# A change to a kernel

A Trainium2 kernel in Tile for eight cores. Each change is traced through the code before it is run; then its result is given, and at the end why.

## The inputs

From the reference program:

~~~python
kernel_name = 'mk_perceiver_d1_seqx_r4_cfb34f'
~~~

The reference program's inputs, by name, type and shape, before any split over the cores:

~~~text
x: bfloat16 [8, 64, 256]
ctx_1024: bfloat16 [8, 1601, 256]
L0_xattn_W_kv: bfloat16 [256, 512]
L0_xattn_W_q: bfloat16 [256, 256]
L0_xattn_W_proj: bfloat16 [256, 256]
L0_xattn_b_proj: bfloat16 [256]
L0_attn_Wq: bfloat16 [256, 256]
L0_attn_bq: bfloat16 [256]
L0_attn_Wk: bfloat16 [256, 256]
L0_attn_bk: bfloat16 [256]
L0_attn_Wv: bfloat16 [256, 256]
L0_attn_bv: bfloat16 [256]
L0_attn_Wo: bfloat16 [256, 256]
L0_attn_bo: bfloat16 [256]
L0_attn_layerscale: bfloat16 [256]
L0_ffn_Wg: bfloat16 [256, 1]
L0_ffn_Wq: bfloat16 [256, 256]
L0_ffn_Wk: bfloat16 [256, 256]
L0_ffn_Wv: bfloat16 [256, 256]
L0_ffn_Wo: bfloat16 [256, 256]
~~~

## The kernel

This version passes the check below.

~~~python
from contextlib import ExitStack
from concourse import bass, mybir
F32 = mybir.dt.float32
BF16 = mybir.dt.bfloat16
ALU = mybir.AluOpType
ACTF = mybir.ActivationFunctionType
AX = mybir.AxisListType
D = 256
NQ = 64
NT = 13
LAST = 65
EPS = 1e-5
CHUNKS = [(256, 512), (512, 1024), (1024, 1600)]
def input_shard_spec():
    every = ("core_a", "core_b", "hbm")
    return {"x": (every, None, None), "ctx_1024": (every, None, None)}
def kernel(tc, ins, outs):
    nc = tc.nc
    out = outs[0]
    V, S, P, T = nc.vector, nc.scalar, nc.gpsimd, nc.tensor
    with ExitStack() as es:
        cp = es.enter_context(tc.sbuf_pool(name="const", bufs=1))
        wp = es.enter_context(tc.sbuf_pool(name="work", bufs=2))
        ps_o = es.enter_context(tc.psum_pool(name="ps_o", bufs=1))
        ms = es.enter_context(ExitStack())
        ms.enter_context(tc.manual_schedule(engines={V.engine, S.engine, T.engine, P.engine, nc.sync.engine}))
        def load(eng, name, shape, src, dtype=BF16):
            t = cp.tile(shape, dtype, name=name)
            eng.dma_start(out=t[:], in_=src)
            return t
        def wload(eng, key, cols=256):
            return load(eng, "w_" + key, [128, 2, cols], ins[key][:, :].rearrange("(k p) f -> p k f", p=128))
        def col(eng, key):
            src = ins[key]
            src = src[:, :].rearrange("f o -> (f o)") if len(src.shape) == 2 else src[:]
            return load(eng, "c_" + key, [128, 2], src.rearrange("(k p) -> p k", p=128))
        cen = cp.tile([128, 2, D], BF16, name="cen")
        ident = cp.tile([128, 128], BF16, name="ident")
        zt = cp.tile([128, 512], BF16, name="zt")
        hm = cp.tile([128, 2, 4], F32, name="hm")
        on256 = cp.tile([128, 128], BF16, name="on256")
        ones = cp.tile([128, 128], BF16, name="ones")
        vaug = cp.tile([128, NT, 8, 33], BF16, name="vaug")
        V.memset(zt[:], 0.0)
        V.memset(cen[:], -1.0 / 256)
        V.memset(ident[:], 0.0)
        sy = nc.sync
        ctxT = cp.tile([128, 2, NT * 128], BF16, name="ctxT")
        xT = cp.tile([128, 2, NQ], BF16, name="xT")
        wkv = cp.tile([128, 2, 512], BF16, name="wkv")
        kvsrc = ins["L0_xattn_W_kv"][:, :].rearrange("(k p) f -> p k f", p=128)
        ctx0 = ins["ctx_1024"]
        sy.dma_start_transpose(out=xT[:], in_=ins["x"][0, :, :])
        c0 = load(S, "c0", [128, 2, D], ctx0[0, 0:256, :].rearrange("(t p) f -> p t f", p=128))
        P.dma_start(out=wkv[:, :, 0:256], in_=kvsrc[:, :, 0:256])
        wq = wload(S, "L0_xattn_W_q")
        S.preload_act_table_set("natural_log_exp_and_others")
        S.dma_start(out=wkv[:, :, 256:512], in_=kvsrc[:, :, 256:512])
        for i, (lo, hi) in enumerate(CHUNKS):
            sy.dma_start_transpose(out=ctxT[:, :, lo:hi], in_=ctx0[0, lo:hi, :])
        sy.dma_start(out=ctxT[:, :, 1600], in_=ctx0[0, 1600, :].rearrange("(k p) -> p k", p=128))
        craw = cp.tile([128, 6, D], BF16, name="craw")
        sy.dma_start_transpose(out=craw[:, 0:2, :], in_=ins["L0_attn_Wq"][:, :])
        sy.dma_start_transpose(out=craw[:, 2:4, :], in_=ins["L0_attn_Wk"][:, :])
        woT = cp.tile([128, 2, D], BF16, name="woT")
        sy.dma_start_transpose(out=woT[:], in_=ins["L0_attn_Wo"][:, :])
        lsrow = ins["L0_attn_layerscale"][:].rearrange("(o f) -> o f", o=1)
        lsb = load(sy, "lsb", [128, D], lsrow.broadcast_to([128, D]))
        bvc = col(sy, "L0_attn_bv")
        sy.dma_start(out=craw[:, 4:6, :], in_=ins["L0_xattn_W_proj"][:, :].rearrange("(k p) f -> p k f", p=128))
        wproj = craw[:, 4:6, :]
        x_sb = cp.tile([128, D], BF16, name="x_sb")
        V.memset(x_sb[NQ:128, :], 0.0)
        rows = cp.tile([128, D], BF16, name="rows")
        V.memset(rows[:], 0.0)
        for i, key in enumerate(("L0_xattn_b_proj", "L0_attn_bq", "L0_attn_bk", "L0_attn_bo")):
            sy.dma_start(out=rows[i : i + 1, :], in_=ins[key][:].rearrange("(o f) -> o f", o=1))
        rscale = cp.tile([4, D], BF16, name="rscale")
        V.memset(rscale[:], 1.0)
        sy.dma_start(out=rscale[3:4, :], in_=lsrow)
        wgc = col(sy, "L0_ffn_Wg")
        sy.dma_start(out=x_sb[0:NQ, :], in_=ins["x"][0, :, :])
        bvB = cp.tile([128, 2, 128], BF16, name="bvB")
        awv = wload(sy, "L0_attn_Wv")
        fwq = wload(sy, "L0_ffn_Wq")
        fwk = wload(sy, "L0_ffn_Wk")
        fwv = wload(sy, "L0_ffn_Wv")
        fwo = wload(sy, "L0_ffn_Wo")
        V.memset(hm[:], 0.25)
        V.memset(on256[:], 1.0 / 256)
        V.memset(ones[:], 1.0)
        V.memset(vaug[:, :, :, 32:33], 1.0)
        P.affine_select(out=cen[:], in_=cen[:], pattern=[[128, 2], [-1, D]], compare_op=ALU.not_equal, fill=255.0 / 256, base=0, channel_multiplier=1)
        P.affine_select(out=ident[:], in_=ident[:], pattern=[[-1, 128]], compare_op=ALU.not_equal, fill=1.0, base=0, channel_multiplier=1)
        P.affine_select(out=hm[:], in_=hm[:], pattern=[[-64, 2], [-16, 4]], compare_op=ALU.is_ge, fill=0.0, base=0, channel_multiplier=1)
        P.affine_select(out=hm[:], in_=hm[:], pattern=[[64, 2], [16, 4]], compare_op=ALU.is_ge, fill=0.0, base=15, channel_multiplier=-1)
        hm4 = cp.tile([128, 4], F32, name="hm4")
        P.tensor_tensor(out=hm4[:], in0=hm[:, 0, :], in1=hm[:, 1, :], op=ALU.add)
        hmq = cp.tile([128, 4, NQ], BF16, name="hmq")
        V.tensor_copy(out=hmq[:], in_=hm4[:].unsqueeze(2).broadcast_to([128, 4, NQ]))
        hm2 = cp.tile([128, 2], F32, name="hm2")
        P.tensor_tensor(out=hm2[:], in0=hm4[:, 0:2], in1=hm4[:, 2:4], op=ALU.add)
        hm2q = cp.tile([128, 2, NQ], BF16, name="hm2q")
        P.tensor_copy(out=hm2q[:], in_=hm2[:].unsqueeze(2).broadcast_to([128, 2, NQ]))
        main = ExitStack()
        ps_w = main.enter_context(tc.psum_pool(name="ps_w", bufs=3))
        ps_s = main.enter_context(tc.psum_pool(name="ps_s", bufs=2))
        warm = ps_s.tile([128, 1024], F32, name="warm", tag="sp")
        def spin(n):
            for i in range(n):
                T.matmul(warm[:, (i % 2) * 512 : (i % 2) * 512 + 512], lhsT=zt[:, 0:128], rhs=zt[:], start=True, stop=True)
        spin(5)
        kt = cp.tile([128, 2, NT * 128], BF16, name="kt")
        po = ps_o.tile([128, 8, 33], F32, name="po", tag="po")
        qbd = cp.tile([128, 2, 4, NQ], BF16, name="qbd")
        def rows_of(t):
            return LAST if t == 12 else 128
        def kproj(t, eng=None, two=True, between=None):
            n = 256 if two else rows_of(t)
            kp = ps_w.tile([128, 2, 256], F32, name="kp", tag="w")
            for h in range(2):
                for k in range(2):
                    T.matmul(kp[:, h, :n], lhsT=wkv[:, k, h * 128 : (h + 1) * 128], rhs=ctxT[:, k, t * 128 : t * 128 + n], start=k == 0, stop=k == 1)
                if between is not None and h == 0:
                    between()
            (eng or V.tensor_copy)(out=kt[:, :, t * 128 : t * 128 + n], in_=kp[:, :, :n])
        def vproj(tt):
            vp = ps_w.tile([128, 2, 256], F32, name="vp", tag="w")
            for i, t in enumerate(tt):
                n = rows_of(t)
                for k in range(2):
                    T.matmul(vp[:n, i, :], lhsT=ctxT[:, k, t * 128 : t * 128 + n], rhs=wkv[:, k, 256:512], start=k == 0, stop=k == 1)
            for i, t in enumerate(tt):
                n = rows_of(t)
                V.tensor_copy(
                    out=vaug[:n, t, :, 0:32].rearrange("p h (j d) -> p h j d", j=2),
                    in_=vp[:n, i, :].rearrange("p (j h d) -> p h j d", j=2, h=8),
                )
        def scores(t):
            n = rows_of(t)
            sp = ps_s.tile([128, 1024], F32, name="sp", tag="sp")
            for h in range(2):
                for r in range(2):
                    sl = slice(64 * r, 64 * r + 64)
                    T.matmul(
                        sp[:n, r * 512 : (r + 1) * 512].rearrange("p (i h q) -> p h i q", i=4, h=2)[:, h],
                        lhsT=kt[sl, h, t * 128 : t * 128 + n],
                        rhs=qbd[sl, h, :, :],
                        start=True,
                        stop=True,
                        tile_position=(64 * r, 0),
                        skip_group_check=True,
                    )
            pt = wp.tile([128, 8, 2, NQ], BF16, name="pt", bufs=10)
            S.activation(out=pt[:n].rearrange("p a h q -> p (a h q)"), in_=sp[:n, :], func=ACTF.Exp)
            return pt
        def av(t, pt):
            n = rows_of(t)
            for p in range(8):
                T.matmul(po[:, p, :], lhsT=pt[:n, p, :, :].rearrange("p a b -> p (a b)"), rhs=vaug[:n, t, p, :], start=False, stop=t == NT - 1 and p == 7, skip_group_check=True)
        xcp = ps_w.tile([128, 2, NQ], F32, name="xcp", tag="w")
        for e in range(2):
            for k in range(2):
                T.matmul(xcp[:, e, :], lhsT=cen[:, k, e * 128 : (e + 1) * 128], rhs=xT[:, k, :], start=k == 0, stop=k == 1)
        c0p = ps_s.tile([128, 2, 8, 128], BF16, name="c0p", tag="sp")
        for t in range(2):
            for k in range(2):
                T.transpose(out=c0p[:, t, k, :], in_=c0[:, t, k * 128 : (k + 1) * 128], identity=ident[:])
        xsq = wp.tile([128, 2, NQ], BF16, name="xsq")
        S.activation(out=xsq[:], in_=xcp[:], func=ACTF.Square)
        xcb0 = wp.tile([128, 2, NQ], BF16, name="xcb0")
        V.tensor_copy(out=xcb0[:], in_=xcp[:])
        S.copy(out=ctxT[:, :, 0:128], in_=c0p[:, 0, 0:2, :])
        V.tensor_copy(out=ctxT[:, :, 128:256], in_=c0p[:, 1, 0:2, :])
        var0 = ps_w.tile([128, NQ], F32, name="var0", tag="w")
        for k in range(2):
            T.matmul(var0[:], lhsT=on256[:], rhs=xsq[:, k, :], start=k == 0, stop=k == 1)
        T.matmul(po[:].rearrange("p a b -> p (a b)"), lhsT=zt[:, 0:128], rhs=zt[:, 0:264], start=True, stop=False, skip_group_check=True)
        ln0 = wp.tile([128, NQ], F32, name="ln0")
        S.activation(out=ln0[:], in_=var0[:], func=ACTF.Ln, bias=EPS)
        rb0 = wp.tile([128, NQ], F32, name="rb0")
        S.activation(out=rb0[:], in_=ln0[:], func=ACTF.Exp, scale=-0.5)
        qps = ps_w.tile([128, 2, NQ], F32, name="qps", tag="w")
        def queries():
            for h in range(2):
                for k in range(2):
                    T.matmul(qps[:, h, :], lhsT=wq[:, k, h * 128 : (h + 1) * 128], rhs=xcb0[:, k, :], start=k == 0, stop=k == 1)
        queries()
        kproj(0, S.copy, False)
        kproj(1, S.copy, False)
        qn0 = wp.tile([128, 2, NQ], BF16, name="qn0")
        V.tensor_tensor(out=qn0[:], in0=qps[:], in1=rb0[:].unsqueeze(1).broadcast_to([128, 2, NQ]), op=ALU.mult)
        for h in range(2):
            V.tensor_tensor(out=qbd[:, h], in0=qn0[:, h].unsqueeze(1).broadcast_to([128, 4, NQ]), in1=hmq[:], op=ALU.mult)
        wov = cp.tile([128, 2, D], BF16, name="wov")
        bvo = cp.tile([128, D], BF16, name="bvo")
        vo = cp.tile([128, D], BF16, name="vo")
        voc = cp.tile([128, D], BF16, name="voc")
        aTT = cp.tile([128, 128], BF16, name="aTT")
        aT = cp.tile([128, 2, 128], BF16, name="aT")
        onT = cp.tile([128, 3, NQ], BF16, name="onT")
        ks = cp.tile([128, 3, NQ], BF16, name="ks")
        kn = cp.tile([128, 3, NQ], BF16, name="kn")
        for t_ in (bvo, vo, voc, aTT, aT, onT, ks, kn):
            P.memset(t_[:], 0.0)
        ident2 = cp.tile([128, NQ], F32, name="ident2")
        P.tensor_tensor(out=ident2[:], in0=ident[:, 0:NQ], in1=ident[:, NQ:128], op=ALU.add)
        tri = cp.tile([128, NQ], F32, name="tri")
        P.memset(tri[:], 1e-30)
        for g in range(2):
            sl = slice(64 * g, 64 * g + 64)
            P.affine_select(out=tri[sl], in_=tri[sl], pattern=[[-1, NQ]], compare_op=ALU.is_gt, fill=0.0, base=0, channel_multiplier=1)
        def fused(ps_u):
            pp = ps_u.tile([128, 2, D], F32, name="wov_ps", tag="u4")
            for d in range(2):
                for k in range(2):
                    T.matmul(pp[:, d, :], lhsT=awv[:, k, d * 128 : (d + 1) * 128], rhs=wols[:, k, :], start=k == 0, stop=k == 1)
            return pp
        def fused_bias():
            pb = ps_o.tile([128, D], F32, name="bvo_ps", tag="po")
            for k in range(2):
                T.matmul(pb[:], lhsT=bvB[:, k, :], rhs=wols[:, k, :], start=k == 0, stop=k == 1)
            return pb
        rowc = cp.tile([128, D], BF16, name="rowc")
        P.memset(rowc[:], 0.0)
        rowqk = cp.tile([128, 2, D], BF16, name="rowqk")
        P.memset(rowqk[:], 0.0)
        std = cp.tile([128, 128], BF16, name="std")
        P.memset(std[:], 0.0)
        sqa = cp.tile([128, 3, NQ], BF16, name="sqa")
        P.memset(sqa[:], 0.0)
        sqe = cp.tile([128, 3, NQ], BF16, name="sqe")
        sel = cp.tile([128, 4, 128], BF16, name="sel")
        P.tensor_copy(out=sel[:], in_=ident[:, 0:4].unsqueeze(2).broadcast_to([128, 4, 128]))
        cw = cp.tile([128, 6, D], BF16, name="cw")
        csum = cp.tile([128, 6], F32, name="csum")
        def centre(i):
            sl = slice(2 * i, 2 * i + 2)
            if i == 0:
                half = cp.tile([128, 2, 128], F32, name="half")
                P.tensor_tensor(out=half[:], in0=craw[:, sl, 0:128], in1=craw[:, sl, 128:256], op=ALU.add)
                w = 64
                while w:
                    P.tensor_tensor(out=half[:, :, 0:w], in0=half[:, :, 0:w], in1=half[:, :, w : 2 * w], op=ALU.add)
                    w //= 2
                P.tensor_scalar(out=csum[:, sl], in0=half[:, :, 0], scalar1=-1.0 / 256, scalar2=0.0, op0=ALU.mult, op1=ALU.add)
                P.tensor_tensor(out=cw[:, sl, :], in0=craw[:, sl, :], in1=csum[:, sl].unsqueeze(2).broadcast_to([128, 2, D]), op=ALU.add)
                return
            V.reduce_sum(out=csum[:, sl], in_=craw[:, sl, :], axis=AX.X)
            V.tensor_scalar(out=csum[:, sl], in0=csum[:, sl], scalar1=-1.0 / 256, scalar2=None, op0=ALU.mult)
            P.tensor_tensor(out=cw[:, sl, :], in0=craw[:, sl, :], in1=csum[:, sl].unsqueeze(2).broadcast_to([128, 2, D]), op=ALU.add)
        def centre_rows():
            rsum = cp.tile([4, 1], F32, name="rsum")
            V.reduce_sum(out=rsum[:], in_=rows[0:4, :], axis=AX.X)
            V.tensor_scalar(out=rsum[:], in0=rsum[:], scalar1=-1.0 / 256, scalar2=None, op0=ALU.mult)
            P.tensor_tensor(out=rowc[0:4, :], in0=rows[0:4, :], in1=rsum[:].broadcast_to([4, D]), op=ALU.add)
        wqT, wkT, wprc = cw[:, 0:2, :], cw[:, 2:4, :], cw[:, 4:6, :]
        centre(0)
        wols = cp.tile([128, 2, D], BF16, name="wols")
        P.tensor_tensor(out=wols[:], in0=woT[:], in1=lsb[:].unsqueeze(1).broadcast_to([128, 2, D]), op=ALU.mult)
        wgB = cp.tile([128, 2, 128], BF16, name="wgB")
        P.tensor_copy(out=bvB[:], in_=bvc[:].unsqueeze(2).broadcast_to([128, 2, 128]))
        P.tensor_copy(out=wgB[:], in_=wgc[:].unsqueeze(2).broadcast_to([128, 2, 128]))
        pts = {}
        def sc_(*tt):
            for t in tt:
                pts[t] = scores(t)
        def av_(t):
            av(t, pts.pop(t))
        kproj(2, None, False)
        sc_(0, 1)
        kproj(3, None, False)
        vproj([0, 1])
        sc_(2)
        kproj(4)
        vproj([2, 3])
        av_(0)
        sc_(3, 4)
        kproj(6)
        vproj([4, 5])
        av_(1)
        sc_(5, 6)
        kproj(8)
        vproj([6, 7])
        av_(2)
        P.tensor_tensor(out=rows[0:4, :], in0=rows[0:4, :], in1=rscale[:], op=ALU.mult)
        sc_(7, 8)
        kproj(10)
        centre(1)
        kproj(12, None, False)
        vproj([8, 9])
        centre_rows()
        sc_(9, 10)
        vproj([10, 11])
        vproj([12])
        centre(2)
        av_(3)
        for i in range(2):
            P.tensor_scalar(out=rowqk[0:4, i, :], in0=rowc[0:4, :], scalar1=ident[0:4, 1 + i : 2 + i], scalar2=0.0, op0=ALU.mult, op1=ALU.add)
        every = cp.tile([NQ, 8, D], BF16, name="every")
        parts = [slice(0, 24), slice(24, 64)]
        gather = ExitStack()
        cc = gather.enter_context(tc.collective(replica_groups=[list(range(8))], shared_outs=[every[sl] for sl in parts], sems=2))
        sc_(11, 12)
        for t in range(4, 12):
            av_(t)
        main.close()
        av_(12)
        mine = cp.tile([NQ, D], BF16, name="mine")
        okc = cp.tile([128, 2], BF16, name="okc")
        okn = cp.tile([1, 1], mybir.dt.int32, name="okn")
        def within(l, i):
            cl = wp.tile([128, 8], F32, name="cl")
            V.tensor_scalar(out=cl[:], in0=l, scalar1=1e-18, scalar2=1e18, op0=ALU.max, op1=ALU.min)
            V.scalar_tensor_tensor(out=cl[:], in0=cl[:], scalar=1.0, in1=l, op0=ALU.mult, op1=ALU.is_equal, accum_out=okc[:, i : i + 1])
        def finish(slow, po):
            pools = ExitStack()
            ps_t = pools.enter_context(tc.psum_pool(name="ps_t", bufs=1, reuse_waits="tile"))
            xtok = ps_t.tile([128, D], F32, name="xtok")
            xct_bank = ps_t.tile([128, 512], F32, name="xct_bank")
            xct = xct_bank[:, 0 : 2 * NQ].rearrange("p (a b) -> p a b", a=2)
            def idle(bank, n):
                if not slow:
                    for i in range(n):
                        T.matmul(bank, lhsT=zt[:, 0:128], rhs=zt[:, 0 : bank.shape[1]], start=True, stop=True, skip_group_check=True)
            xct_f = xct[:].rearrange("p a b -> p (a b)")
            early = ExitStack()
            ps_u = early.enter_context(tc.psum_pool(name="ps_u", bufs=1, reuse_waits="tile"))
            def add(o, lhsT, rhs, start=False):
                T.matmul(o, lhsT=lhsT, rhs=rhs, start=start, stop=False, skip_group_check=True)
            def bias(i):
                add(xtok[:], sel[:, i, :], rows[:])
                for e in range(2):
                    add(xct[:, e, :], rowc[:, e * 128 : (e + 1) * 128], sel[:, i, 0:NQ])
            add(xtok[:], ident[:], x_sb[:], start=True)
            add(xct_f, zt[:, 0:128], zt[:, 0:128], start=True)
            for e in range(2):
                for k in range(2):
                    add(xct[:, e, :], cen[:, k, e * 128 : (e + 1) * 128], xT[:, k, :])
            bias(0)
            bias(3)
            ri = wp.tile([128, 8], F32, name="ri")
            on = wp.tile([128, 8, 16], BF16, name="on")
            V.reciprocal(out=ri[:], in_=po[:, :, 32])
            for j in range(2):
                sl = slice(64 * j, 64 * j + 64)
                V.tensor_tensor(out=on[sl], in0=po[sl, :, 16 * j : 16 * j + 16], in1=ri[sl, :].unsqueeze(2).broadcast_to([64, 8, 16]), op=ALU.mult)
            tp = ps_u.tile([128, 128], BF16, name="onT_ps", tag="u1")
            T.transpose(out=tp[:], in_=on[:].rearrange("p a b -> p (a b)"), identity=ident[:])
            V.tensor_copy(out=onT[:, 0:2, :].rearrange("p a b -> p (a b)"), in_=tp[:])
            if not slow:
                within(po[:, :, 32], 0)
                wov_ps = fused(ps_u)
            for e in range(2):
                for j in range(2):
                    add(xct[:, e, :], wprc[:, j, e * 128 : (e + 1) * 128], onT[:, j, :])
            if not slow:
                bvo_ps = fused_bias()
            S.activation(out=sqa[:, 0:2, :], in_=xct[:], func=ACTF.Square)
            V.tensor_copy(out=aT[:, :, 0:NQ], in_=xct[:])
            P.tensor_scalar(out=sqe[:], in0=sqa[:], scalar1=EPS, scalar2=0.0, op0=ALU.mult, op1=ALU.add)
            flat = lambda ap: ap.rearrange("p a b -> p (a b)")
            var = ps_u.tile([128, NQ + 1], F32, name="var_a", tag="u1")
            for k in range(2):
                T.matmul(var[:, 0:NQ], lhsT=on256[:], rhs=sqa[:, k, :], start=k == 0, stop=k == 1)
            for k in range(2):
                T.matmul(var[:, NQ : NQ + 1], lhsT=flat(sqa[:, k : k + 2, :]), rhs=on256[:, 0:1], start=k == 0, stop=k == 1)
            us = []
            for i, w in enumerate((wqT, wkT)):
                u = ps_u.tile([128, 2 * NQ], F32, name="u%d" % i, tag="u%d" % (2 + i))
                for e in range(2):
                    for k in range(2):
                        T.matmul(u[:, e * NQ : (e + 1) * NQ], lhsT=w[:, k, e * 128 : (e + 1) * 128], rhs=aT[:, k, 0:NQ], start=e + k == 0, stop=False, skip_group_check=True)
                us.append(u)
            lnv = wp.tile([128, NQ + 1], F32, name="lnv")
            S.activation(out=lnv[:], in_=var[:], func=ACTF.Ln, bias=EPS)
            S.activation(out=std[:, 0:NQ], in_=lnv[:, 0:NQ], func=ACTF.Exp, scale=0.5)
            rca = wp.tile([128, 1], F32, name="rca")
            S.activation(out=rca[:], in_=lnv[:, NQ : NQ + 1], func=ACTF.Exp, scale=-0.5)
            for i, u in enumerate(us):
                for e in range(2):
                    T.matmul(u[:, e * NQ : (e + 1) * NQ], lhsT=rowqk[:, i, e * 128 : (e + 1) * 128], rhs=std[:, 0:NQ], start=False, stop=True, skip_group_check=True)
            if not slow:
                V.tensor_copy(out=wov[:], in_=wov_ps[:])
                V.tensor_copy(out=bvo[0:1, :], in_=bvo_ps[0:1, :])
            uq, uk = us
            qs, qn = [wp.tile([128, 2 * NQ], BF16, name=nm) for nm in ("aq", "aqs")]
            S.activation(out=qn[:], in_=uq[:], func=ACTF.Square)
            S.activation(out=flat(kn[:, 0:2, :]), in_=uk[:], func=ACTF.Square)
            V.tensor_copy(out=qs[:], in_=uq[:])
            V.tensor_copy(out=flat(ks[:, 0:2, :]), in_=uk[:])
            nrm = ps_u.tile([128, NQ + 1], F32, name="nrm", tag="u0")
            for e in range(2):
                T.matmul(nrm[:, 0:NQ], lhsT=on256[:], rhs=sqe[:, e, :], start=e == 0, stop=False)
            for e in range(2):
                T.matmul(nrm[:, 0:NQ], lhsT=on256[:], rhs=qn[:, e * NQ : (e + 1) * NQ], start=False, stop=e == 1)
            for e in range(2):
                T.matmul(nrm[:, NQ : NQ + 1], lhsT=flat(sqe[:, e : e + 2, :]), rhs=on256[:, 0:1], start=e == 0, stop=False)
            for e in range(2):
                T.matmul(nrm[:, NQ : NQ + 1], lhsT=flat(kn[:, e : e + 2, :]), rhs=on256[:, 0:1], start=False, stop=e == 1)
            vo_ps = ps_o.tile([128, D], F32, name="vo_ps", tag="po")
            T.matmul(vo_ps[:], lhsT=std[:], rhs=bvo[:], start=True, stop=False)
            for k in range(2):
                T.matmul(vo_ps[:], lhsT=aT[:, k, :], rhs=wov[:, k, :], start=False, stop=k == 1)
            sc = ps_u.tile([128, NQ], F32, name="sc", tag="u1")
            for e in range(2):
                T.matmul(sc[:], lhsT=flat(ks[:, e : e + 2, :]), rhs=qs[:, e * NQ : (e + 1) * NQ], start=e == 0, stop=e == 1)
            for j in range(2):
                add(xtok[:], onT[:, j : j + 2, :].rearrange("p a b -> p (a b)"), wproj[:, j, :])
            if not slow:
                spare = ps_u.tile([128, 512], F32, name="spare", tag="u4")
                idle(spare[:], 4)
            lnr = wp.tile([NQ, NQ + 1], F32, name="lnr")
            S.activation(out=lnr[:], in_=nrm[0:NQ, :], func=ACTF.Ln, bias=EPS * EPS)
            rr = wp.tile([NQ, NQ + 1], F32, name="rr")
            S.activation(out=rr[:], in_=lnr[:], func=ACTF.Exp, scale=-0.5)
            vos = wp.tile([NQ, 1], F32, name="vos")
            S.activation(out=vo[0:NQ, :], in_=vo_ps[0:NQ, :], func=ACTF.Copy, scale=rca[0:NQ, :], accum_out=vos[:])
            z = wp.tile([NQ, NQ], F32, name="z")
            V.scalar_tensor_tensor(out=z[:], in0=sc[0:NQ, :], scalar=rr[:, NQ : NQ + 1], in1=rr[:, 0:NQ], op0=ALU.mult, op1=ALU.mult)
            V.tensor_scalar(out=vos[:], in0=vos[:], scalar1=1.0 / 256, scalar2=None, op0=ALU.mult)
            V.tensor_scalar(out=voc[0:NQ, :], in0=vo_ps[0:NQ, :], scalar1=rca[0:NQ, :], scalar2=vos[:], op0=ALU.mult, op1=ALU.subtract)
            ez = wp.tile([NQ, NQ], F32, name="ez")
            S.activation(out=ez[:], in_=z[:], func=ACTF.Exp, scale=-1.0 / 16, bias=4.1588830833596715)
            e1 = wp.tile([NQ, NQ], F32, name="e1")
            S.activation(out=e1[:], in_=ez[:], func=ACTF.Ln, bias=1.0)
            S.activation(out=aTT[0:NQ, 0:NQ], in_=e1[:], func=ACTF.Exp, scale=-1.0)
            for e in range(2):
                add(xct[:, e, :], voc[:, e * 128 : (e + 1) * 128], aTT[:, 0:NQ])
            add(xtok[:], aTT[:], vo[:])
            if not slow:
                idle(spare[:], 1)
            sq = wp.tile([128, 2, NQ], BF16, name="sq")
            S.activation(out=sq[:], in_=xct[:], func=ACTF.Square)
            xcb = wp.tile([128, 2, NQ], BF16, name="xcb")
            S.copy(out=xcb[:], in_=xct[:])
            xlo = wp.tile([128, 2, NQ], BF16, name="xlo")
            sqd = wp.tile([128, 2, 2, NQ], BF16, name="sqd")
            V.tensor_copy(out=sqd[:], in_=sq[:].unsqueeze(2).broadcast_to([128, 2, 2, NQ]))
            V.tensor_tensor(out=xlo[:], in0=xct[:], in1=xcb[:], op=ALU.subtract)
            var = ps_u.tile([128, NQ], F32, name="var_f", tag="u0")
            for k in range(2):
                T.matmul(var[:], lhsT=on256[:], rhs=sq[:, k, :], start=k == 0, stop=k == 1)
            lnv = wp.tile([128, NQ], F32, name="lnv_f")
            S.activation(out=lnv[:], in_=var[:], func=ACTF.Ln, bias=EPS)
            rb = wp.tile([128, NQ], F32, name="rb_f")
            S.activation(out=rb[:], in_=lnv[:], func=ACTF.Exp, scale=-0.5)
            gp = ps_u.tile([128, NQ], F32, name="gp", tag="u1")
            fk = ps_u.tile([128, 2, NQ], F32, name="fk", tag="u3")
            fq = ps_u.tile([128, 2, NQ], F32, name="fq", tag="u2")
            for g in range(2):
                for k in range(2):
                    T.matmul(fk[:, g, :], lhsT=fwk[:, k, g * 128 : (g + 1) * 128], rhs=xcb[:, k, :], start=k == 0, stop=k == 1)
            varc = ps_u.tile([128, 1], F32, name="varc", tag="u4")
            for k in range(2):
                T.matmul(varc[:], lhsT=sqd[:, k, :, :].rearrange("p a b -> p (a b)"), rhs=on256[:, 0:1], start=k == 0, stop=k == 1)
            for i, xx in enumerate((xcb, xlo)):
                for k in range(2):
                    T.matmul(gp[:], lhsT=wgB[:, k, :], rhs=xx[:, k, :], start=i + k == 0, stop=i + k == 2)
            for g in range(2):
                for k in range(2):
                    T.matmul(fq[:, g, :], lhsT=fwq[:, k, g * 128 : (g + 1) * 128], rhs=xcb[:, k, :], start=k == 0, stop=k == 1)
            if not slow:
                fv = ps_o.tile([128, 128], F32, name="fv", tag="po")
                for g in range(2):
                    for k in range(2):
                        T.matmul(fv[64 * g : 64 * g + 64, :], lhsT=xcb[:, k, :], rhs=fwv[:, k, g * 128 : (g + 1) * 128], start=k == 0, stop=k == 1, skip_group_check=True)
            else:
                fv = ps_o.tile([NQ, D], F32, name="fv", tag="po")
                for k in range(2):
                    T.matmul(fv[:], lhsT=xcb[:, k, :], rhs=fwv[:, k, :], start=k == 0, stop=k == 1)
            idle(xct_bank[:], 1)
            km = wp.tile([128, 2, 2, NQ], BF16, name="fkm")
            kT = wp.tile([128, 2, NQ], BF16, name="fkT")
            V.tensor_copy(out=kT[:], in_=fk[:])
            P.tensor_tensor(
                out=km[:],
                in0=kT[:].unsqueeze(2).broadcast_to([128, 2, 2, NQ]),
                in1=hm2q[:].rearrange("p (o i) q -> p o i q", o=1).broadcast_to([128, 2, 2, NQ]),
                op=ALU.mult,
            )
            zr = wp.tile([128, NQ], F32, name="zr")
            V.tensor_tensor(out=zr[:], in0=gp[:], in1=rb[:], op=ALU.mult)
            qT = wp.tile([128, 2, NQ], BF16, name="fqT")
            V.tensor_tensor(out=qT[:], in0=fq[:], in1=rb[:].unsqueeze(1).broadcast_to([128, 2, NQ]), op=ALU.mult)
            rc = wp.tile([128, 1], F32, name="rc")
            S.activation(out=rc[:], in_=varc[:], func=ACTF.Ln, bias=EPS)
            S.activation(out=rc[:], in_=rc[:], func=ACTF.Exp, scale=-0.5)
            yr = wp.tile([128, NQ], F32, name="yr")
            S.activation(out=yr[:], in_=zr[:], func=ACTF.Exp, scale=-1.0)
            if not slow:
                fvr = wp.tile([128, 8, 17], BF16, name="fvr")
                S.activation(out=fvr[:, :, 0:16], in_=fv[:].rearrange("p (h d) -> p h d", d=16), func=ACTF.Copy, scale=rc[:])
            early.close()
            ps_f = pools.enter_context(tc.psum_pool(name="ps_f", bufs=1, reuse_waits="tile"))
            s4 = ps_f.tile([128, 4, 512], F32, name="s4", tag="s4")
            if not slow:
                fp_ = wp.tile([128, 4, 2, NQ], BF16, name="fp_")
                for g in range(2):
                    for i in range(2):
                        for j in range(4):
                            T.matmul(
                                s4[64 * g : 64 * g + 64, j, i * NQ : (i + 1) * NQ],
                                lhsT=km[32 * j : 32 * j + 32, g, i, :],
                                rhs=qT[32 * j : 32 * j + 32, g, :],
                                start=True,
                                stop=True,
                                tile_position=(32 * j, 64 * g),
                                skip_group_check=True,
                            )
                idle(xct_bank[:], 3)
                S.activation(out=fp_[:].rearrange("p j i q -> p j (i q)"), in_=s4[:, :, 0:128], func=ACTF.Exp, scale=rc[:])
            else:
                rb2 = wp.tile([128, 2, NQ], F32, name="rb2")
                V.tensor_copy(out=rb2[:], in_=rb[:].unsqueeze(1).broadcast_to([128, 2, NQ]))
                for j in range(4):
                    for i in range(2):
                        for g in range(2):
                            T.matmul(
                                s4[64 * g : 64 * g + 64, j, i * NQ : (i + 1) * NQ],
                                lhsT=qT[32 * j : 32 * j + 32, g, :],
                                rhs=km[32 * j : 32 * j + 32, g, i, :],
                                start=True,
                                stop=True,
                                tile_position=(32 * j, 64 * g),
                                skip_group_check=True,
                            )
            V.tensor_scalar(out=yr[:], in0=yr[:], scalar1=1.0, scalar2=3e38, op0=ALU.add, op1=ALU.min)
            junk = wp.tile([128, NQ], F32, name="junk")
            yc = wp.tile([128, 1], F32, name="yc")
            V.scalar_tensor_tensor(out=junk[:], in0=yr[:], scalar=1.0, in1=ident2[:], op0=ALU.mult, op1=ALU.mult, accum_out=yc[:])
            if not slow:
                V.tensor_tensor(out=fvr[:, :, 16], in0=fvr[:, :, 15], in1=fvr[:, :, 15], op=ALU.is_equal)
            rank = wp.tile([128, 1], F32, name="rank")
            V.scalar_tensor_tensor(out=junk[:], in0=yr[:], scalar=yc[:], in1=tri[:], op0=ALU.subtract, op1=ALU.is_lt, accum_out=rank[:])
            lim = 31.5
            if not slow:
                fvm = wp.tile([128, 8 * 17], BF16, name="fvm")
                V.scalar_tensor_tensor(out=fvm[:], in0=rank[:].broadcast_to([128, 136]), scalar=lim, in1=fvr[:].rearrange("p a b -> p (a b)"), op0=ALU.is_lt, op1=ALU.mult)
                fvm = fvm[:].rearrange("p (a b) -> p a b", b=17)
            else:
                mr = wp.tile([128, 1], F32, name="mr")
                V.tensor_scalar(out=mr[:], in0=rank[:], scalar1=lim, scalar2=rc[:], op0=ALU.is_lt, op1=ALU.mult)
                fvs = wp.tile([NQ, 16, 17], BF16, name="fvs")
                V.tensor_scalar(out=fvs[:, :, 0:16], in0=fv[:].rearrange("p (h d) -> p h d", d=16), scalar1=mr[0:NQ, :], scalar2=None, op0=ALU.mult)
                V.tensor_scalar(out=fvs[:, :, 16], in0=rank[0:NQ, :].broadcast_to([NQ, 16]), scalar1=lim, scalar2=None, op0=ALU.is_lt)
            gm = wp.tile([128, 1], F32, name="gm")
            V.reciprocal(out=gm[:], in_=yc[:])
            V.tensor_scalar(out=gm[:], in0=rank[:], scalar1=lim, scalar2=gm[:], op0=ALU.is_lt, op1=ALU.mult)
            if not slow:
                fo = ps_f.tile([128, 8, 17], F32, name="fo", tag="fo")
                for p in range(8):
                    for g in range(2):
                        sl = slice(64 * g, 64 * g + 64)
                        T.matmul(fo[sl, p, :], lhsT=fp_[sl, p // 2, p % 2, :], rhs=fvm[sl, p, :], start=True, stop=True, tile_position=(64 * g, 64 * g), skip_group_check=True)
            else:
                mcol = wp.tile([NQ, 128], BF16, name="mcol")
                V.tensor_scalar(out=mcol[:], in0=rank[0:NQ, :].broadcast_to([NQ, 128]), scalar1=lim, scalar2=None, op0=ALU.is_lt)
                mps = ps_f.tile([128, NQ], BF16, name="mps", tag="fo")
                T.transpose(out=mps[:], in_=mcol[:], identity=ident[:NQ, :NQ])
                mrow = wp.tile([128, NQ], F32, name="mrow")
                V.tensor_scalar(out=mrow[:], in0=mps[:], scalar1=1e30, scalar2=-1e30, op0=ALU.mult, op1=ALU.add)
                lg = wp.tile([128, 8, NQ], F32, name="lg")
                wide = [128, 8, NQ]
                V.tensor_tensor(
                    out=lg[:].rearrange("p (j i) k -> p j (i k)", i=2),
                    in0=s4[:, :, 0:128],
                    in1=rb2[:].rearrange("p (o i) k -> p o (i k)", o=1).broadcast_to([128, 4, 128]),
                    op=ALU.mult,
                )
                V.tensor_tensor(out=lg[:], in0=lg[:], in1=mrow[:].unsqueeze(1).broadcast_to(wide), op=ALU.add)
                mx = wp.tile([128, 8], F32, name="mx")
                V.reduce_max(out=mx[:], in_=lg[:], axis=AX.X)
                V.tensor_tensor(out=lg[:], in0=lg[:], in1=mx[:].unsqueeze(2).broadcast_to(wide), op=ALU.subtract)
                fps = wp.tile([128, 8, NQ], BF16, name="fps")
                S.activation(out=fps[:], in_=lg[:], func=ACTF.Exp)
                ptp = ps_f.tile([NQ, 8, 128], BF16, name="ptp", tag="s4")
                for p in range(8):
                    T.transpose(out=ptp[:, p, :], in_=fps[:, p, :], identity=ident[:])
                pts_ = wp.tile([NQ, 8, 128], BF16, name="pts_")
                V.tensor_copy(out=pts_[:], in_=ptp[:])
                fo = ps_f.tile([128, 8, 17], F32, name="fo", tag="fo")
                for p in range(8):
                    for g in range(2):
                        T.matmul(fo[64 * g : 64 * g + 64, p, :], lhsT=pts_[:, p, 64 * g : 64 * g + 64], rhs=fvs[:, g * 8 + p, :], start=True, stop=True, tile_position=(0, 64 * g), skip_group_check=True)
            idle(xct_bank[:], 3)
            fri = wp.tile([128, 8], F32, name="fri")
            V.reciprocal(out=fri[:], in_=fo[:, :, 16])
            fon = wp.tile([128, 8, 16], BF16, name="fon")
            V.scalar_tensor_tensor(out=fon[:], in0=fo[:, :, 0:16], scalar=gm[:], in1=fri[:].unsqueeze(2).broadcast_to([128, 8, 16]), op0=ALU.mult, op1=ALU.mult)
            if not slow:
                within(fo[:, :, 16], 1)
            tp = ps_o.tile([128, 128], BF16, name="fonT_ps", tag="po")
            T.transpose(out=tp[:], in_=fon[:].rearrange("p a b -> p (a b)"), identity=ident[:])
            V.tensor_copy(out=flat(onT[:, 0:2, :]), in_=tp[:])
            if not slow:
                okp = ps_f.tile([128, 1], F32, name="okp", tag="s4")
                for i in range(2):
                    T.matmul(okp[:], lhsT=ones[:], rhs=okc[:, i : i + 1], start=i == 0, stop=i == 1)
                V.tensor_copy(out=okn[:], in_=okp[0:1, :])
                idle(xct_bank[:], 1)
            for j in range(2):
                T.matmul(xtok[:], lhsT=flat(onT[:, j : j + 2, :]), rhs=fwo[:, j, :], start=False, stop=j == 1, skip_group_check=True)
            S.copy(out=mine[:], in_=xtok[0:NQ, :])
            pools.close()
        def exact_cross_attention():
            with tc.psum_pool(name="ps_x", bufs=1) as ps_x:
                px_o = ps_o.tile([128, 8, 33], F32, name="px_o", tag="po")
                for p in range(8):
                    r, i = divmod(p, 4)
                    sl = slice(64 * r, 64 * r + 64)
                    sx = ps_x.tile([128, 2048], F32, name="sx", tag="sx")
                    for h in range(2):
                        for c0 in range(0, 1601, 512):
                            w = min(512, 1601 - c0)
                            T.matmul(sx[64 * h : 64 * h + 64, c0 : c0 + w], lhsT=qbd[sl, h, i, :], rhs=kt[sl, h, c0 : c0 + w], start=True, stop=True, tile_position=(64 * r, 64 * h), skip_group_check=True)
                    nm = wp.tile([128, 1], F32, name="nm")
                    V.reduce_max(out=nm[:], in_=sx[:, 0:1601], axis=AX.X)
                    V.tensor_scalar(out=nm[:], in0=nm[:], scalar1=-1.0, scalar2=None, op0=ALU.mult)
                    px = wp.tile([128, 1601], BF16, name="px", bufs=1)
                    S.activation(out=px[:], in_=sx[:, 0:1601], func=ACTF.Exp, bias=nm[:])
                    tx = ps_x.tile([128, NT, 128], BF16, name="tx", tag="tx")
                    for t in range(NT):
                        T.transpose(out=tx[: rows_of(t), t, :], in_=px[:, 128 * t : 128 * t + rows_of(t)], identity=ident[:])
                    qx = wp.tile([128, NT, 128], BF16, name="qx", bufs=1)
                    V.tensor_copy(out=qx[:, 0:12, :], in_=tx[:, 0:12, :])
                    V.tensor_copy(out=qx[:LAST, 12, :], in_=tx[:LAST, 12, :])
                    for t in range(NT):
                        n = rows_of(t)
                        T.matmul(px_o[:, p, :], lhsT=qx[:n, t, :], rhs=vaug[:n, t, p, :], start=t == 0, stop=t == NT - 1, skip_group_check=True)
            return px_o
        finish(False, po)
        good = nc.values_load(okn[:], min_val=0, max_val=4096)
        with tc.If(good != 2048, preferred_fallthrough_block=False):
            finish(True, exact_cross_attention())
        for sl, recv in zip(parts, cc.sems):
            cc.remote_dma_broadcast_einops(every[sl], mine[sl], remote_sem=recv, repeat="R p f -> S p R f")
        for sl, recv in zip(parts, cc.sems):
            cc.wait_inc(recv, 16, acquire=[every[sl]])
        gather.close()
        for sl, eng in zip(parts[::-1], (nc.sync, S)):
            eng.dma_start(out=out[:, sl, :].rearrange("b q d -> q b d"), in_=every[sl])
~~~

## The check

Each version is built for the chip and then run in the instruction-level simulator with its race detector on. The run must end, and the outputs must be finite and agree with the reference within bounds. A version can fail by a data race, a semaphore race, a deadlock, NaN or inf, wrong values, a read of memory that it has not written, or a refusal by the build. The simulator fills memory that was never written with NaN and refuses most reads of bytes that still belong to an earlier tile. Tile gives a tile its slot at its first write; tiles of one tag take their slots in the order in which the code first writes them, while other ready work may be reordered; a deadlock over slots is found when the kernel is built.

## Change 1, to the kernel above

~~~diff
--- before.py
+++ after.py
@@ -162,20 +162,21 @@
         for e in range(2):
             for k in range(2):
                 T.matmul(xcp[:, e, :], lhsT=cen[:, k, e * 128 : (e + 1) * 128], rhs=xT[:, k, :], start=k == 0, stop=k == 1)
-        c0p = ps_s.tile([128, 2, 8, 128], BF16, name="c0p", tag="sp")
-        for t in range(2):
-            for k in range(2):
-                T.transpose(out=c0p[:, t, k, :], in_=c0[:, t, k * 128 : (k + 1) * 128], identity=ident[:])
+        c0p = [p_.tile([128, 2, 128], BF16, name="c0p", tag=tag) for p_, tag in ((ps_w, "w"), (ps_s, "sp"))]
+        def transposed(t):
+            for k in range(2):
+                T.transpose(out=c0p[t][:, k, :], in_=c0[:, t, k * 128 : (k + 1) * 128], identity=ident[:])
+        transposed(0)
         xsq = wp.tile([128, 2, NQ], BF16, name="xsq")
         S.activation(out=xsq[:], in_=xcp[:], func=ACTF.Square)
         xcb0 = wp.tile([128, 2, NQ], BF16, name="xcb0")
         V.tensor_copy(out=xcb0[:], in_=xcp[:])
-        S.copy(out=ctxT[:, :, 0:128], in_=c0p[:, 0, 0:2, :])
-        V.tensor_copy(out=ctxT[:, :, 128:256], in_=c0p[:, 1, 0:2, :])
+        S.copy(out=ctxT[:, :, 0:128], in_=c0p[0][:])
         var0 = ps_w.tile([128, NQ], F32, name="var0", tag="w")
         for k in range(2):
             T.matmul(var0[:], lhsT=on256[:], rhs=xsq[:, k, :], start=k == 0, stop=k == 1)
-        T.matmul(po[:].rearrange("p a b -> p (a b)"), lhsT=zt[:, 0:128], rhs=zt[:, 0:264], start=True, stop=False, skip_group_check=True)
+        transposed(1)
+        V.tensor_copy(out=ctxT[:, :, 128:256], in_=c0p[1][:])
         ln0 = wp.tile([128, NQ], F32, name="ln0")
         S.activation(out=ln0[:], in_=var0[:], func=ACTF.Ln, bias=EPS)
         rb0 = wp.tile([128, NQ], F32, name="rb0")
@@ -269,6 +270,7 @@
             av(t, pts.pop(t))
         kproj(2, None, False)
         sc_(0, 1)
+        T.matmul(po[:].rearrange("p a b -> p (a b)"), lhsT=zt[:, 0:128], rhs=zt[:, 0:264], start=True, stop=False, skip_group_check=True)
         kproj(3, None, False)
         vproj([0, 1])
         sc_(2)
~~~

### Trace

1. The diff, hunk by hunk.
 - Hunk 1a: the single `c0p` `[128, 2, 8, 128]` BF16 in `ps_s` tag "sp" becomes a list of two `[128, 2, 128]` BF16 tiles, `c0p[0]` in `ps_w` tag "w" and `c0p[1]` in `ps_s` tag "sp". The transposes move into `transposed(t)`, with t = 0 issued at the old place.
 - Hunk 1b: `S.copy` reads `c0p[0][:]`. After the `var0` matmuls come `transposed(1)` and the V copy into `ctxT[:, :, 128:256]`.
 - Hunk 1c and hunk 2: the zeroing matmul of `po` moves from after `var0` to after `sc_(0, 1)`.

2. Names and shapes. The comprehension's iterable names `ps_w` and `ps_s`, both opened above it. `transposed` closes over the kernel's `c0`; the loop variable `c0` in `exact_cross_attention` is local to that function. `c0p[t][:, k, :]` is `[128, 128]` BF16, matching the BF16 input and `ident`. The copies take `[128, 2, 128]` into `[128, 2, 128]`. PSUM sources go only to S and V, with SBUF outputs, which are legal.

3. Space. A new tile is 2 × 128 × 2 = 512 bytes, under the 2048 of `kp`, so a "w" slot stays one bank. `warm` and `sp` hold the "sp" slot at 4096 bytes. Banks: 1 (`ps_o`) + 3 + 2 × 2 = 8, unchanged and full.

4. Do the "w" slots still rotate? First writes now run `xcp` slot 0, `c0p[0]` slot 1, `var0` slot 2, `qps` slot 0, `kp(0)` slot 1, `kp(1)` slot 2, `kp(2)` slot 0.
 - `qps` needs `xcp` finished: its readers are `xsq` on S and `xcb0` on V, both waiting only on earlier PE work.
 - `kp(0)` needs the `S.copy` of `c0p[0]`, whose output it reads anyway.
 - `kp(1)` needs `var0` read by `Ln`, which stands before `kp(0)`'s copy on S.
 - `kp(2)` needs `qps` read by `qn0`, which needs `rb0` from S, also earlier. No slot waits on a later instruction.

5. The "sp" slots: `warm` slot 0, `c0p[1]` slot 1, `sp(0)` slot 0, `sp(1)` slot 1, `sp(2)` slot 0. `spin(5)` is the only use of `warm` and precedes everything. `sp(1)` waits on the V copy of `c0p[1]`, which is ahead of `qn0` on V. The rotation is clean.

6. Could the new engine order form a cycle? PE: `xcp`, `transposed(0)`, `var0`, `transposed(1)`, queries, `kproj(0)`, `kproj(1)`. S: `xsq`, `copy`, `Ln`, `Exp`, then the two `kp` copies. V: `xcb0`, the `c0p[1]` copy, `qn0`. `var0` waits for `xsq`, which waits for `xcp`. The S copy waits for `transposed(0)`, ahead of `var0`. The V copy waits for `transposed(1)`, which waits on nothing from V beyond earlier work. Every edge points backwards.

7. Is `ctxT` written before each read? `kproj(0, S.copy, False)` has n = 128 and reads columns 0:128 from the S copy; `kproj(1, S.copy, False)` reads 128:256 from the V copy, both earlier in the code. `kproj(2)` reads 256:384 from the first chunk. Middle `kproj(4)` with n = 256 reads 512:768, and the last, t = 12, has n = 65 and reads 1536:1601. The last two are untouched by the diff.

8. Written bits under the transposes. The PSUM page of the Trainium skill says a 1- or 2-byte transpose overwrites, clears the bank's bits, and puts each element at its own address where pairs form aligned words. Here rows are 128 unit-step elements at byte offsets 0 and 256, so that holds. No open accumulation shares these banks: `var0` and `po` have others, and later `kp` and `sp` matmuls start with `start=True`.

9. Is `po` zeroed before it is accumulated? The first `start=False` use is `av_(0)`, after `vproj([2, 3])`. The moved matmul precedes `kproj(3)`, so on PE it comes earlier; the same skill page says PSUM writes land in issue order. It writes 8 × 33 = 264 columns, exactly `po`, with `start=True`, setting those bits on zeros. Any other "po" tile (such as `bvo_ps` or `px_o`) comes after the main loop.

10. Does its new neighbour interfere? The scores' row tiles write the two banks of an `sp` slot, and `zt` into `po` writes the `ps_o` bank. No bank is shared with them, nor with the S `Exp` reading `sp`.

11. Weighing: nothing found leads to a failure. The riskiest new access is `c0p[0]` sharing the three "w" slots; it closes on `S.copy(out=ctxT[:, :, 0:128], in_=c0p[0][:])`, which frees slot 1 before `kproj(0)` needs it. The forecast is a pass.

Verdict before the run: it passes the check (chance of passing: 95 in 100).

### Result

The version passed the check.

## Why change 1 passed

A near version read memory that it had not written, or went out of bounds:

~~~text
concourse.bass_interp.WorkerFailure: Worker process crashed during simulation: 1 (exit code 1), 2 (exit code 1), 3 (exit code 1), 4 (exit code 1), 5 (exit code 1), 6 (exit code 1), 7 (exit code 1), 8 (exit code 1)
Worker 1 raised RuntimeError: Attempt to read data for psum tensor c0p_206 (id: 5) accessed memory that's uninitialized
(The other workers' errors are in this exception's `raised`, and on stderr.)
~~~

From that version to this one:

~~~diff
--- before.py
+++ after.py
@@ -173,9 +173,9 @@
         V.tensor_copy(out=xcb0[:], in_=xcp[:])
         S.copy(out=ctxT[:, :, 0:128], in_=c0p[0][:])
-        V.tensor_copy(out=ctxT[:, :, 128:256], in_=c0p[1][:])
         var0 = ps_w.tile([128, NQ], F32, name="var0", tag="w")
         for k in range(2):
             T.matmul(var0[:], lhsT=on256[:], rhs=xsq[:, k, :], start=k == 0, stop=k == 1)
         transposed(1)
+        V.tensor_copy(out=ctxT[:, :, 128:256], in_=c0p[1][:])
         ln0 = wp.tile([128, NQ], F32, name="ln0")
         S.activation(out=ln0[:], in_=var0[:], func=ACTF.Ln, bias=EPS)
~~~

The easiest break is the order of `transposed(1)` and `V.tensor_copy(out=ctxT[:, :, 128:256], in_=c0p[1][:])`. Once the transposes sit behind a function, the copy no longer stands visibly beside its writer. Here `transposed(1)` is called on the line directly before it, so the copy has an earlier writer to wait for. Only then does `kproj(1, S.copy, False)` read `ctxT` columns 128:256.

The near version differs only in that copy's place: it stood before `var0` and `transposed(1)`. Tile tracks dependencies in code order, so the copy had no earlier write of its tile to wait for. The message reports a read of PSUM tensor `c0p_206` as uninitialized. Both tiles carry the name `c0p`, so the message alone does not tell them apart; it is `c0p[1]`, because `c0p[0]` is written in full by `transposed(0)` before `S.copy` in both versions.

The rest holds too. The three "w" slots free in order: `kp(0)` takes the slot of `c0p[0]` only after the `S.copy` whose output it needs. The zeroing matmul of `po` still precedes `av_(0)` on TensorE, and the PSUM page of the Trainium skill has PSUM writes land in issue order. The simulator pass settles nothing about the chip.

The trace in hindsight. The forecast was right. Step 6 decided it, with the order that the near version lacked, the V copy waiting for `transposed(1)`; step 7, which requires both copies before `kproj(0)` and `kproj(1)`, is true but holds in the near version as well. One phrase is false: step 5 says `spin(5)` "precedes everything", but several memsets, the DMA loads and four `affine_select` calls come before it in the code; it does precede every other matmul and every other "sp" tile, so the rotation stands. The slot order 0, 1, 2, 0, 1, 2, 0, the total of 1 + 3 + 4 = 8 banks and the 264 columns of `po` recount correctly. Step 11 named the "w" rotation as riskiest, while the near version's fault lay in `c0p[1]`. The result shows no build deadlock over either tag and no unwritten read in the simulator.

To carry over. When writes to a PSUM tile move into a helper called once per tile, check that each reader stands after the call that writes its own tile, since Tile orders a read only behind writes that precede it in the code.
